# A change to a kernel

A Trainium2 kernel in raw Bass. Each change is traced through the code before it is run; then its result is given, and at the end why.

## The inputs

The reference program's inputs, by name, type and shape:

~~~text
x: float32 [1, 2048, 256]
ctx_1024: float32 [1, 1601, 256]
mask_1x1xSxS2_ik0: int32 [1, 1, 2048, 1601]
L0_attn_Wq: float32 [256, 256]
L0_attn_Wk: float32 [256, 256]
L0_attn_Wv: float32 [256, 256]
L0_attn_q_gamma: float32 [16]
L0_attn_q_beta: float32 [16]
L0_attn_k_gamma: float32 [16]
L0_attn_k_beta: float32 [16]
L0_attn_Wo: float32 [256, 256]
L0_attn_bo: float32 [256]
L0_xattn_Wq: float32 [256, 256]
L0_xattn_bq: float32 [256]
L0_xattn_Wk: float32 [256, 256]
L0_xattn_bk: float32 [256]
L0_xattn_Wv: float32 [256, 256]
L0_xattn_bv: float32 [256]
L0_xattn_Wo: float32 [256, 256]
L0_xattn_bo: float32 [256]
L0_ffn_weight: float32 [256, 256]
L0_ffn_bias: float32 [256]
L1_attn_w_attn: float32 [768, 256]
L1_attn_b_attn: float32 [768]
L1_attn_w_proj: float32 [256, 256]
L1_attn_b_proj: float32 [256]
L1_attn_w_fc: float32 [1024, 256]
L1_attn_b_fc: float32 [1024]
L1_attn_w_mlp_proj: float32 [256, 1024]
L1_attn_b_mlp_proj: float32 [256]
L1_xattn_q_w: float32 [256, 256]
L1_xattn_q_b: float32 [256]
L1_xattn_k_w: float32 [256, 256]
L1_xattn_k_b: float32 [256]
L1_xattn_v_w: float32 [256, 256]
L1_xattn_v_b: float32 [256]
L1_xattn_o_w: float32 [256, 256]
L1_xattn_o_b: float32 [256]
L1_ffn_gate_w: float32 [8, 256]
L1_ffn_gate_bias: float32 [8]
L1_ffn_w1: float32 [8, 512, 256]
L1_ffn_w2: float32 [8, 256, 512]
L1_ffn_w3: float32 [8, 512, 256]
L1_ffn_sw1: float32 [512, 256]
L1_ffn_sw2: float32 [256, 512]
L1_ffn_sw3: float32 [512, 256]
~~~

## The kernel

This version passes the check below. Parts that the changes do not touch are left out, as marked.

~~~python
from contextlib import ExitStack, contextmanager
import numpy as np
import concourse.bass as bass
from concourse import mybir
F32 = mybir.dt.float32
BF16 = mybir.dt.bfloat16
F16 = mybir.dt.float16
F32R = mybir.dt.float32r
I32 = mybir.dt.int32
I16 = mybir.dt.int16
FP8 = mybir.dt.float8e4
ALU = mybir.AluOpType
# ... lines 13 to 16 left out
S = 2048
S2 = 1601
D = 256
H = 16
HD = D // H
# ... lines 22 to 25 left out
HALF = S // 2
KQ = HD * 3
# ... lines 28 to 36 left out
MASKED = -float(2 ** 30)
# ... lines 38 to 44 left out
def phase(nc):
# ... lines 46 to 49 left out
    def sem(name):
        assert len(sems) < PHASE_SEMAPHORES
        sems.append(nc.alloc_semaphore(name=f"{name}_{number}", num=first + len(sems)))
        return sems[-1]
# ... lines 54 to 58 left out
    def __init__(self, eng, sem, start=0):
        self.eng, self.sem, self.n = eng, sem, start
# ... lines 61 to 64 left out
def attention_phase(nc, e, keys, causal, masked, loads, query, key, value, ahead, projection, normed, eps, kept=None,
# ... lines 66 to 68 left out
    slots = []
    for kt, (a, n) in enumerate(k_tiles):
        for half in range(2):
            first = max(0, a - half * HALF) if causal else 0
            if first < HALF:
                slots.append((kt, n, half, first, causal and a // HALF == half, half == 1))
    ns = len(slots)
    units = []
    for t in range(NT):
        cut = tiles((t + 1) * P, CH) if causal else tiles(keys, -(-keys // -(-keys // CH)))
        units += [(t, i, a, w, causal and a + w == (t + 1) * P) for i, (a, w) in enumerate(cut)]
    nu = len(units)
    pieces_max = max(u[1] for u in units) + 1
    M_BANKS, S_FIRST, O_BANK, P_SLOTS = 3, 3, 7, 4
# ... lines 83 to 88 left out
    last_wide = max(i for i, job in enumerate(work) if job[-1] == CH)
    front = ([("cut", i) for i in range(last_wide)] + [("value", t) for t in range(led)]
             + [("cut", i) for i in range(last_wide, len(work))] + [("value", t) for t in range(led, nk)])
    place = {item: f for f, item in enumerate(front)}
    width = [HALF - slot[3] for slot in slots]
    lead = (0.46 if masks_ahead else 0.36 if causal else 0.28 if not masked else 0.21) * sum(width)
    turn = max(n for n in range(ns) if sum(width[n + 1:ns - 2]) >= lead)
    ring = list(range(turn + 1, ns)) + list(range(turn + 1))
# ... lines 97 to 100 left out
    before = {n: share[ring[i - 1]] if i else 0 for i, n in enumerate(ring)}
    early_units = share[ns - 1]
    with ExitStack() as held, phase(nc) as sem:
# ... lines 104 to 106 left out
        stacks = [held.enter_context(nc.sbuf_tensor(f"stack{i}_{number}", [P, 2 * S], F16))[:, :] for i in range(3)]
# ... lines 108 to 111 left out
        s_ready, exp_done, pv_done = sem("s_ready"), sem("exp_done"), sem("pv_done")
# ... lines 113 to 125 left out
        rec_in = [sem(f"rec_in{c}") for c in range(NC)]
        biased, o_weights_in, sums_spread, inverted = sem("biased"), sem("o_weights_in"), sem("sums_spread"), sem("inverted")
        last_scaled, summed, measured, rooted = sem("last_scaled"), sem("summed"), sem("measured"), sem("rooted")
        last_in = [sem(f"last_in{i}") for i in range(2)]
        centre, normed_sem, counted, added = (sem(n) for n in ("centre", "normed", "counted", "added"))
        turned_back, fetched, weights_in = sem("turned_back"), sem("fetched"), sem("weights_in")
        ahead_in = sem("ahead_in")
        if masks_ahead:
            mask_chain, mask_in = sem("mask_chain"), [sem(f"mask_in{i}") for i in range(2)]
        if select:
            selected = sem("selected")
        v_weights, v_source, v_bias = value
        O_PS = e.ps[:, O_BANK, :]
        heads_out = [slots_memory[:, c * S:(c + 1) * S] for c in range(NC)]
        at = NC * S
        w_out = slots_memory[:, at:at + NC * D].rearrange("p (k n) -> p k n", k=NC)
        at += NC * D
        sums = [slots_memory[:, at + c * P:at + c * P + P] for c in range(NC)]
        last_row, shift = sums[0], e.shift
        rec = [stacks[1 + c].bitcast(F32) for c in range(NC)]
        rows_of, heads_of = (P, P - HD), (slice(0, 8), slice(8, H - 1))
        residual = e.x_nat if kept is None else kept
        PAIR_BANKS = (1, 2, 3, 4, 5, 6, O_BANK, 0)
        OPENED = 4
        of_O = e.osb[(H - 1) % 2]
        def out_bank(t):
            return e.ps[:, PAIR_BANKS[t // 2], (t % 2) * D:(t % 2) * D + D]
# ... lines 153 to 158 stand in the diff
        def front_bank(item):
            return e.ps[:, S_FIRST + place[item] % FRONT, :]
        def store(eng, i):
            job, dst, o, a, n = work[i]
            eng.wait_ge(high, i + 1)
            eng.wait_ge(low, i + 1)
            eng.dma_start(dst[8 * o:8 * o + 8, :, :, a:a + n].rearrange("h d s t -> (h d) s t"),
                          parts[:, i % SLOTS, :, 0:n]).then_inc(stored[i % SLOTS], 16)
        def stored_until(eng, count):
            for j in range(SLOTS):
                eng.wait_ge(stored[j], 16 * len(range(j, count, SLOTS)))
        def quarter(j, rows=32):
            return slice(32 * j, 32 * j + rows)
        def group_rows(stack, g, row, rows):
            return stack[g * ROWS + row:g * ROWS + row + rows, :]
        def place_last(eng, half, some):
            eng.wait_ge(last_scaled, 2 * half + 2)
            eng.wait_ge(scaled, 2 * NC)
            two = slice(2 * half, 2 * half + 2)
            for j in some:
                eng.dma_start(heads_out[1][7:P:8, :].rearrange("d (b j c) -> d b j c", j=4, c=P)[:, two, j, :],
                              of_O[quarter(j, HD), :].rearrange("d (b c) -> d b c", c=P)[:, two, :]).then_inc(last_in[half], 16)
        with nc.Block() as block:
            @block.sync
            def _(sp):
                def load(h):
                    b = h % 3
                    if keys % P and h < 3:
                        sp.wait_ge(pads_set, b + 1)
                    if h >= 3:
                        sp.wait_ge(s_ready, (h - 2) * ns)
                    for row, (k_part, q_part) in zip(range(0, KQ, HD), ((0, 0), (0, 1), (1, 0))):
                        for g in range(2):
                            sp.dma_start(group_rows(ks[b], g, row, HD)[:, 0:keys], e.kd[h, :, k_part, 0:keys]).then_inc(stack_in[b], 16)
                            sp.dma_start(group_rows(qs[b], g, row, HD), e.qd[h, :, q_part, :]).then_inc(stack_in[b], 16)
                def set_units(b):
                    if keys % P:
                        sp.wait_ge(pads_set, b + 1)
                    for g in range(2):
                        sp.dma_start(group_rows(ks[b], g, KQ, KM - KQ), e.units).then_inc(units_in, 16)
                def place_max(h):
                    b = h % 3
                    sp.wait_ge(max_chain, MAX_STEPS * (h + 1))
                    if h:
                        sp.wait_ge(max_in, 32 * h)
                    sp.dma_start(e.md.rearrange("s t (b c) -> b (s t) c", b=4), e.mturn).then_inc(max_out, 16)
                    sp.wait_ge(max_out, 16 * (h + 1))
                    for g in range(2):
                        sp.dma_start(group_rows(qs[b], g, KQ, KM - KQ), e.md.rearrange("s t c -> s (t c)")).then_inc(max_in, 16)
                def keep_out(h):
                    sp.wait_ge(o_copied, h + 1)
                    src = e.osb[h % 2]
                    sp.dma_start(e.sd[h].rearrange("(b j c) -> j b c", j=4, c=P),
                                 src[HD:P:32, :].rearrange("j (b c) -> j b c", c=P)).then_inc(o_out[h % 2], 16)
                    for j in range(4):
                        sp.dma_start(heads_out[h // 8][h % 8:P:8, :].rearrange("d (b j c) -> d b j c", j=4, c=P)[:, :, j, :],
                                     src[quarter(j, HD), :].rearrange("d (b c) -> d b c", c=P)).then_inc(o_out[h % 2], 16)
                def heads_stored(count):
                    for b in range(2):
                        sp.wait_ge(o_out[b], 80 * len(range(b, count, 2)))
                def load_sums(c):
                    heads_stored(heads_of[c].stop)
                    if c:
                        sp.wait_ge(parts_set, 5)
                    sp.dma_start(sums[c][0:rows_of[c]], e.sd[heads_of[c]].rearrange("h (a n) -> (h a) n", n=P)).then_inc(sums_in, 16)
                def store_inverse(c):
                    sp.wait_ge(rec_made, c + 1)
                    sp.dma_start(e.rd[8 * c:8 * c + 8].rearrange("h (a n) -> (h a) n", n=P), sums[c]).then_inc(rec_out, 16)
                def load_inverse(c):
                    sp.wait_ge(rec_out, 16 * (c + 1))
                    sp.wait_ge(s_ready, (14 + c) * ns)
                    for a in range(0, S, HALF):
                        src = e.rd[8 * c:8 * c + 8, a:a + HALF].unsqueeze(0).broadcast_to([HD, 8, HALF])
                        sp.dma_start(rec[c][:, a:a + HALF], src).then_inc(rec_in[c], 16)
                for dst, src in loads:
                    sp.dma_start(dst, src).then_inc(loaded, 16)
                for dst, src in ahead:
                    sp.dma_start(dst, src).then_inc(ahead_in, 16)
                if reach_of is not None:
                    for c in range(NC):
                        sp.dma_start(stacks[1 + c].bitcast(F32)[:, 0:S2], reach_of[c * P:(c + 1) * P, :]).then_inc(reach_in, 16)
                set_units(0)
                for i in range(0, len(work), 2):
                    store(sp, i)
                    if i == n_first + 2:
                        stored_until(sp, n_first)
                        load(0)
                stored_until(sp, len(work))
                if reach_of is not None:
                    sp.wait_ge(reaches, NC)
                for b in (1, 2):
                    set_units(b)
                load(1)
                for c in range(NC):
                    sp.dma_start(w_out[:, c, :], projection[c * P:(c + 1) * P].rearrange("(h d) o -> d h o", d=HD)).then_inc(o_weights_in, 16)
                place_max(0)
                for h in range(H):
                    if h + 2 < H:
                        load(h + 2)
                    if h:
                        keep_out(h - 1)
                    if h == 14:
                        load_inverse(0)
                    if h + 1 < H:
# ... lines 263 to 268 left out
                    elif h == 11:
# ... lines 270 to 273 left out
                for half in range(2):
                    place_last(sp, half, (0, 1))
                if later:
                    sp.wait_ge(later_in, 16 * len(later))
                sp.wait_ge(ahead_in, 16 * len(ahead))
                sp.wait_ge(pv_done, H * nk)
# ... lines 280 to 291 left out
            def _(pool):
# ... lines 293 to 297 left out
                pool.wait_ge(ahead_in, 16 * len(ahead))
                if v_bias:
                    if loads:
                        pool.wait_ge(loaded, 16 * len(loads))
                    shift = e.bv_row.rearrange("p (h d) -> p h d", h=H)
                    for t, (a, n) in enumerate(k_tiles):
# ... lines 304 to 312 left out
                if masks_ahead:
# ... lines 314 to 322 left out
                    stages = [e.mask_stage[:, i * HALF:(i + 1) * HALF] for i in range(2)]
                    read_by = []
                    def fetch(i):
                        name, t, rows, cut = pieces[i]
# ... lines 327 to 329 left out
                        nc.gpsimd.dma_start(stages[i % 2].bitcast(I32)[0:rows, 0:end - start],
                                            e.d[name][t * P:t * P + rows, start:end]).then_inc(mask_in[i % 2], 16)
                    fetch(0)
                    for i, (name, t, rows, cut) in enumerate(pieces):
# ... lines 334 to 336 left out
                        for a, n in cut:
                            stage = stages[i % 2][0:rows, a - cut[0][0]:a - cut[0][0] + n]
                            if name == "mask":
                                chain.link(nc.gpsimd.tensor_scalar(e.mask_add[:, t, a:a + n], stage.bitcast(I32), 0.0, MASKED,
                                                                   ALU.is_equal, ALU.mult))
                            else:
                                chain.link(nc.gpsimd.tensor_scalar(stage, stage.bitcast(I32), 0.0, None, ALU.is_equal))
                                chain.link(nc.gpsimd.tensor_copy(e.mask_one[0:rows, t, a:a + n], stage, saturate=False))
                        read_by.append(chain.n)
                if select:
                    for h in range(H):
                        for n, (kt, rows, half, first, diagonal, last) in enumerate(slots):
                            if diagonal:
                                pool.wait_ge(exp_done, h * ns + n + 1)
                                crossed = e.prob[(h * nk + kt) % P_SLOTS][:, kt * P:(kt + 1) * P]
                                nc.gpsimd.affine_select(crossed, crossed, [[1, P]], ALU.is_ge, 0.0, base=0,
# ... lines 353 to 356 left out
                    pool.wait_ge(weights_in, 16 * 4)
                    scale_weights(nc, e, scale_next)
            @block.scalar
            def _(act):
                def copy_out(h):
                    act.wait_ge(pv_done, (h + 1) * nk)
                    if h >= 2:
                        act.wait_ge(o_out[h % 2], 80 * (h // 2))
                    nc.scalar.activation(e.osb[h % 2], O_PS, ACT.Copy).then_inc(o_copied, 1)
                def cut_high(i):
                    (w, bias, src), dst, o, a, n = work[i]
                    act.wait_ge(front_made, place["cut", i] + 1)
                    if i >= SLOTS:
                        act.wait_ge(stored[i % SLOTS], 16 * (i // SLOTS))
                    nc.scalar.activation(parts[:, i % SLOTS, 0, 0:n], front_bank(("cut", i))[:, 0:n], ACT.Identity,
                                         bias=0.0 if bias is None else bias[:, o:o + 1]).then_inc(high, 1)
                if loads:
                    act.wait_ge(loaded, 16 * len(loads))
                for kind, i in front:
                    if kind == "cut":
                        cut_high(i)
                    else:
                        n = k_tiles[i][1]
                        act.wait_ge(front_made, place[kind, i] + 1)
                        source = front_bank((kind, i))[0:n, 0:D].rearrange("p (h d) -> p h d", h=H)
                        nc.scalar.activation(e.values[0:n, i, :, 0:HD], source, ACT.Copy).then_inc(v_kept, 1)
                for h in range(H):
                    for n, (kt, rows, half, first, diagonal, last) in enumerate(slots):
                        g = h * ns + n
                        tile = h * nk + kt
                        act.wait_ge(s_ready, g + 1)
                        if tile >= P_SLOTS:
                            act.wait_ge(pv_done, tile - P_SLOTS + 1)
                        nc.scalar.activation(e.prob[tile % P_SLOTS][0:rows, half * HALF + first:(half + 1) * HALF],
                                             S_PS(g)[0:rows, first:HALF], ACT.Exp,
                                             scale=e.exp_scale[0:rows, layer:layer + 1]).then_inc(exp_done, 1)
                        if n == 0 and h:
                            copy_out(h - 1)
                copy_out(H - 1)
                nc.scalar.activation(e.std, e.eps5.broadcast_to([P, NT]), ACT.Sqrt).then_inc(rooted, 1)
                act.wait_ge(rooted, 1)
                for half in range(2):
                    place_last(act, half, (2, 3))
                for g in range(NT // 4):
                    four = slice(4 * g, 4 * g + 4)
                    act.wait_ge(measured, g + 1)
                    nc.scalar.activation(e.std[:, four], e.mv[:, four, 1], ACT.Sqrt, bias=eps).then_inc(rooted, 1)
                    if kept is not None and g < OPENED // 2:
                        for t in range(4 * g, 4 * g + 4, 2):
                            both = e.ps[:, PAIR_BANKS[t // 2], :].rearrange("p (t c) -> p t c", t=2)
                            nc.scalar.activation(kept[:, t:t + 2, :], both, ACT.Copy)
                    act.wait_ge(centre, 2 * g + 2)
                    for t in range(4 * g, 4 * g + (4 if g < 3 else 2)):
                        nc.scalar.activation(normed[:, t, :], total(t), ACT.Identity, scale=e.rstd[:, t:t + 1],
                                             bias=shift[:, t:t + 1]).then_inc(normed_sem, 1)
                    if g:
                        act.wait_ge(turned_back, 2 * g - 1)
                        nc.scalar.activation(e.xT[:, 0, (g - 1) * CH:g * CH], e.ps[:, PAIR_BANKS[2 * g - 2], :], ACT.Copy)
                act.wait_ge(turned_back, 2 * g + 1)
                nc.scalar.activation(e.xT[:, 0, g * CH:(g + 1) * CH], e.ps[:, PAIR_BANKS[2 * g], :], ACT.Copy)
            @block.tensor
            def _(pe):
# ... lines 419 to 422 left out
                def made(kind, i):
# ... lines 424 to 426 left out
                    if w is None:
                        for t in range(n // P):
                            at, place_of = bank[:, t * P:(t + 1) * P], a // P + t
                            rows = slice(place_of * 2 * D + src * D + o * P, place_of * 2 * D + src * D + (o + 1) * P)
                            nc.tensor.matmul(at, e.rot_own[:, rows], e.ident, start=True, stop=False)
# ... lines 432 to 445 left out
                def unit(h, u):
                    t, piece, a, w, diagonal = units[u]
                    g, b = h * nu + u, h % 3
                    if u == 0:
                        pe.wait_ge(stack_in[b], 192 * (h // 3 + 1))
                    if g >= M_BANKS:
                        pe.wait_ge(unit_used, g - M_BANKS + 1)
                    bank, first = e.ps[:, g % M_BANKS, :], g % 2 * ROWS
                    rows = slice(first, first + KQ)
                    for j in range(4):
                        last = nc.tensor.matmul(bank[quarter(j), 0:w], qs[b][rows, t * P + 32 * j:t * P + 32 * j + 32],
                                                ks[b][rows, a:a + w], start=True, stop=True)
                    last.then_inc(unit_ready, 1)
                def scores(h, n):
                    kt, rows, half, first, diagonal, _ = slots[n]
                    diagonal = diagonal and not select
                    g, b = h * ns + n, h % 3
                    if n == 0:
                        pe.wait_ge(max_in, 32 * (h + 1))
                    if g >= 2:
                        pe.wait_ge(exp_done, g - 1)
                    groups = -(-rows // 32)
                    for bank in range(2):
                        lo, hi = max(first, bank * CH), (bank + 1) * CH
                        if lo >= hi:
                            continue
                        crossed = diagonal and lo == first
                        at = bank * ROWS
# ... lines 474 to 489 stand in the diff
                        for j in range(-(-rows // 32)):
                            last = nc.tensor.matmul(S_PS(g)[quarter(j), lo:hi], e.big16[0:rows, quarter(j)],
                                                    e.mask_one[0:rows, kt, half * HALF + lo:half * HALF + hi],
                                                    start=False, stop=True)
                    last.then_inc(s_ready, 1)
                def product(h, n):
                    kt, rows, _, _, _, _ = slots[n]
                    tile = h * nk + kt
                    pe.wait_ge(exp_done, h * ns + n + 1)
                    if select:
                        pe.wait_ge(selected, tile + 1)
                    if kt == 0 and h:
                        pe.wait_ge(o_copied, h)
                    if tile == 0 and v_bias:
                        pe.wait_ge(v_shifted, nk)
                    weights = e.prob[tile % P_SLOTS].rearrange("p (b j q) -> p b j q", j=4, q=P)
                    for j in range(4):
                        b0 = max(0, -(-(kt - j) // 4)) if causal else 0
                        if b0 == 4:
                            continue
                        end = kt == (12 + j if causal else nk - 1)
                        last = nc.tensor.matmul(O_PS[quarter(j, HD + 1), b0 * P:CH], e.values[0:rows, kt, h, :],
                                                weights[0:rows, b0:4, j, :], start=(kt == 0), stop=end)
                    last.then_inc(pv_done, 1)
                def open_totals(t):
                    bank = e.ps[:, PAIR_BANKS[t // 2], :]
                    nc.tensor.matmul(bank, e.ident, residual[:, t:t + 2, :].rearrange("p t c -> p (t c)"), start=True, stop=False)
# ... lines 517 to 544 left out
                for u in range(all_units):
                    unit(u // nu, u % nu)
# ... lines 547 to 554 left out
                for n in range(2):
                    scores(0, n)
                    if masked:
                        mask_scores(0, n)
                for h in range(H):
                    for n in range(ns):
                        if n + 2 < ns:
                            scores(h, n + 2)
                        elif h + 1 < H:
                            scores(h + 1, n + 2 - ns)
                        turned = h + (1 if n <= turn else 2)
                        now = range(before[n], share[n]) if turned < H else range(0)
                        middle = -(-len(now) // 2)
                        for u in now[:middle]:
                            unit(turned, u)
                        if masked and h * ns + n + 2 < H * ns:
                            mask_scores(h + (n + 2) // ns, (n + 2) % ns)
                        if slots[n][5]:
                            product(h, n)
                        for u in now[middle:]:
                            unit(turned, u)
                pe.wait_ge(o_weights_in, 16 * NC)
                pe.wait_ge(biased, NT)
                pe.wait_ge(unit_used, H * nu)
                pe.wait_ge(scaled, NC)
                open_totals(0)
                pe.wait_ge(o_copied, H)
                pe.wait_ge(parts_set, 6)
                nc.tensor.matmul(e.ps[:, 0, :], last_row, of_O, start=True, stop=True).then_inc(sums_spread, 1)
                pe.wait_ge(exp_done, H * ns)
# ... lines 585 to 601 left out
            def _(dve):
                def cut_low(i):
                    (w, bias, src), dst, o, a, n = work[i]
                    bank = front_bank(("cut", i))[:, 0:n]
                    dve.wait_ge(high, i + 1)
                    if bias is None:
                        nc.vector.tensor_tensor(parts[:, i % SLOTS, 1, 0:n], bank, parts[:, i % SLOTS, 0, 0:n],
                                                ALU.subtract).then_inc(low, 1)
                    else:
                        nc.vector.scalar_tensor_tensor(out=parts[:, i % SLOTS, 1, 0:n], in0=bank, scalar=bias[:, o:o + 1],
                                                       in1=parts[:, i % SLOTS, 0, 0:n], op0=ALU.add,
                                                       op1=ALU.subtract).then_inc(low, 1)
                def unit(h, u):
                    t, piece, a, w, diagonal = units[u]
                    g = h * nu + u
                    dve.wait_ge(unit_ready, g + 1)
                    src = e.ps[:, g % M_BANKS, 0:w]
                    dst = e.mpart[h % 2][:, t, piece:piece + 1]
                    if diagonal:
                        if g >= 3:
                            dve.wait_ge(unit_used, g - 2)
                        nc.vector.tensor_tensor_reduce(out=e.scrap[:, t % 3, 0:w], in0=src, in1=e.scrap[:, 3, CH - w:CH],
                                                       scale=1.0, scalar=-3.0e38, op0=ALU.add, op1=ALU.max,
                                                       accum_out=dst).then_inc(unit_used, 1)
                    elif masked:
                        if g >= 4:
                            dve.wait_ge(unit_used, g - 3)
                        nc.vector.tensor_tensor_reduce(out=e.scrap[:, g % 4, 0:w], in0=src, in1=e.mask_add[:, t, a:a + w],
                                                       scale=1.0, scalar=-3.0e38, op0=ALU.add, op1=ALU.max,
# ... lines 631 to 636 stand in the diff
                        dve.wait_ge(unit_used, (h + 1) * nu)
                        made = nc.vector.tensor_reduce(e.mfin, e.mpart[h % 2][:, :, 0:pieces_max], AX, ALU.max)
                    else:
                        dve.wait_ge(max_chain, MAX_STEPS * h + step)
                    if step == 1:
                        made = nc.vector.tensor_scalar(e.mrest, e.mfin, -1.0 / MAX_UNITS[1], None, ALU.mult)
                    elif step == 2:
                        made = nc.vector.tensor_scalar(high, e.mrest, MAX_UNITS[1] / MAX_UNITS[0], None, ALU.mult)
                    elif step == 3:
                        made = nc.vector.scalar_tensor_tensor(out=low, in0=high, scalar=-MAX_UNITS[0] / MAX_UNITS[1], in1=e.mrest,
                                                              op0=ALU.mult, op1=ALU.add)
                    elif step == 4:
                        if h:
                            dve.wait_ge(max_out, 16 * h)
                        made = nc.vector.transpose(e.mturn, e.mneg)
                    made.then_inc(max_chain, 1)
                def reach(c):
                    if c == 0:
                        dve.wait_ge(reach_in, 16 * NC)
                    nc.vector.tensor_reduce(e.reach[:, c:c + 1], stacks[1 + c].bitcast(F32)[:, 0:S2], AX, ALU.max,
                                            apply_absolute_value=True).then_inc(reaches, 1)
                def scale_ahead():
                    chain = Chain(dve, scale_chain)
                    dve.wait_ge(reaches, NC + 1)
                    bounds, up, down = (m[:, :, 1:4] for m in (e.bounds, e.up, e.down))
                    product, bias = (e.reach[:, a:a + 6].rearrange("p (k i) -> p k i", k=2) for a in (2, 8))
                    chain.link(nc.vector.tensor_tensor(e.reach[:, 0:1], e.reach[:, 0:1], e.reach[:, 1:2], ALU.max))
# ... lines 664 to 673 left out
                def scale(c):
                    dve.wait_ge(rec_in[c], 16 * NC)
                    for a in range(0, S, HALF):
                        nc.vector.tensor_tensor(heads_out[c][:, a:a + HALF], heads_out[c][:, a:a + HALF],
                                                rec[c][:, a:a + HALF], ALU.mult).then_inc(scaled, 1)
                def invert_last(b):
                    if b == 0:
                        dve.wait_ge(sums_spread, 1)
                    turn = e.scrap_last[:, b * P:(b + 1) * P]
                    nc.vector.reciprocal(turn, e.ps[:, 0, chunks[b]]).then_inc(inverted, 1)
                    dve.wait_ge(inverted, b + 1)
                    nc.vector.tensor_tensor(of_O[:, chunks[b]], of_O[:, chunks[b]], turn, ALU.mult).then_inc(last_scaled, 1)
# ... lines 686 to 701 left out
                    nc.vector.scalar_tensor_tensor(out=shift[:, four], in0=e.mv[:, four, 0], scalar=-1.0, in1=e.rstd[:, four],
                                                   op0=ALU.mult, op1=ALU.mult).then_inc(centre, 1)
                def keep_turned(g):
                    dve.wait_ge(turned_back, 2 * g + 2)
                    nc.vector.tensor_copy(e.xT[:, 1, g * CH:(g + 1) * CH], e.ps[:, PAIR_BANKS[2 * g + 1], :])
                if keys % P:
                    for b in range(3):
                        nc.vector.memset(ks[b][:, keys:nk * P], 1.0).then_inc(pads_set, 1)
                for m in e.mpart:
                    nc.vector.memset(m, -3.0e38).then_inc(parts_set, 1)
                nc.vector.memset(e.values[:, :, :, HD], 1.0).then_inc(parts_set, 1)
                nc.vector.memset(O_PS, 0.0).then_inc(parts_set, 1)
                if causal:
                    nc.vector.memset(e.scrap[:, 3, 0:CH - P], 0.0).then_inc(diagonal_set, 1)
                    nc.vector.tensor_copy(e.scrap[:, 3, CH - P:], e.upper16).then_inc(diagonal_set, 1)
                if loads:
                    dve.wait_ge(loaded, 16 * len(loads))
                for i in range(len(work)):
                    cut_low(i)
                    if reach_of is not None and i in (5, 7):
                        reach((i - 5) // 2)
                dve.wait_ge(parts_set, 4)
                if causal:
                    dve.wait_ge(diagonal_set, 2)
                for u in range(nu):
                    unit(0, u)
                for h in range(1, H):
# ... lines 729 to 735 stand in the diff
                            nc.vector.memset(sums[1], 1.0).then_inc(parts_set, 1)
# ... lines 737 to 742 stand in the diff
                invert(1)
                scale(1)
                chunks = [slice(b * P, (b + 1) * P) for b in range(4)]
                for b in range(4):
                    invert_last(b)
                measure(0)
                centre_of(0)
                measure(1)
                centre_of(1)
                measure(2)
                centre_of(2)
                keep_turned(0)
                measure(3)
                centre_of(3)
                for t in range(NT - 2, NT):
                    dve.wait_ge(centre, 8)
                    nc.vector.tensor_scalar(normed[:, t, :], total(t), e.rstd[:, t:t + 1], shift[:, t:t + 1],
                                            ALU.mult, ALU.add).then_inc(normed_sem, 1)
                for g in range(1, 4):
                    keep_turned(g)
def to_powers(nc, chain, bounds, up, down, factor):
    chain.link(nc.vector.tensor_scalar(up.bitcast(I32), bounds.bitcast(I32), 0x7F800000, None, ALU.bitwise_and))
    chain.link(nc.vector.tensor_scalar(up, up, factor, LEAST_UP, ALU.mult, ALU.max))
    chain.link(nc.vector.reciprocal(down, up))
def scale_weights(nc, e, number):
    for i, bias in enumerate((e.bq_col, e.bk_col)):
        weights, factor = e.w_a[:, :, i * D:(i + 1) * D], e.down[:, i, number:number + 1]
        nc.gpsimd.tensor_scalar(weights, weights, factor, None, ALU.mult)
        nc.gpsimd.tensor_scalar(bias, bias, factor, None, ALU.mult)
def rope_phase(nc, e, more, arena_end, product_names, bias_names):
    G = 4
    N = G * 2 * H
    groups = NT // G
    ROW = G * 2 * D
    with phase(nc) as sem, nc.sbuf_tensor(f"turning_{nc.next_id()}", [P, 4 * ROW + 4 * P], F32) as turning:
# ... lines 778 to 788 left out
        later += [(wide[:, i * P:(i + 1) * P], e.d[n]) for i, n in enumerate(("masked", "upper"))]
# ... lines 790 to 796 left out
        biases = [(bias_cols[:, 6 * k + 2 * i:6 * k + 2 * i + 2], src) for i, pair in enumerate(bias_names) for k, src in enumerate(pair)]
        def ps_rows(g):
            return e.ps[:, (g % 2) * G:(g % 2) * G + G, :].rearrange("p t (r d) -> p (t r) d", d=HD)
        def heads(ap, g):
            return ap[:, g * ROW:(g + 1) * ROW].rearrange("p (r h d) -> p r h d", h=H, d=HD)
        def table(ap, g, dims):
            rows = ap.rearrange("p t a d -> p (t a) d")[:, 2 * G * g:2 * G * (g + 1), dims]
            return rows.unsqueeze(2).broadcast_to([P, 2 * G, H, dims.stop - dims.start])
        low, high = slice(0, HD // 2), slice(HD // 2, HD)
        factors = e.factors
        with nc.Block() as block:
            @block.sync
            def _(sp):
                for i, name in enumerate(("L0_attn_Wq", "L0_attn_Wk")):
                    sp.dma_start(e.w_a[:, :, i * D:(i + 1) * D], e.d[name].rearrange("(k p) o -> p k o", p=P)).then_inc(w_in, 16)
                for g, (a, n) in enumerate(tiles(S, CH)):
# ... lines 813 to 815 left out
                for k in range(2):
                    for i, pair in enumerate(product_names):
# ... lines 818 to 827 left out
            def _(pe):
# ... lines 829 to 840 left out
            def _(act):
# ... lines 842 to 846 left out
                for g in range(groups):
# ... lines 848 to 855 left out
                    if g == 1:
                        act.wait_ge(tables, 2)
                        for half in range(2):
                            some = slice(half * NT, (half + 1) * NT)
# ... lines 860 to 862 left out
            def _(pool):
# ... lines 864 to 881 left out
            def _(dve):
# ... lines 883 to 888 left out
                nc.vector.tensor_reduce(e.r_inv[0][:, 0:NC * 2 * H], per_head, AX, ALU.add).then_inc(inverse, 1)
                dve.wait_ge(inverse, 1)
                nc.vector.scalar_tensor_tensor(out=per_head, in0=e.r_inv[0][:, 0:NC * 2 * H].unsqueeze(2).broadcast_to([P, NC * 2 * H, HD]),
# ... lines 892 to 924 left out
                def rotate(g):
# ... lines 926 to 928 left out
                    own, pairs = heads(y[g % 2], 0), y[g % 2].rearrange("p (r h d two) -> p r h d two", h=H, d=HD // 2, two=2)
                    nc.vector.tensor_tensor(heads(e.rot_own, g), own, table(e.rot_cos, g, slice(0, HD)), ALU.mult).then_inc(rotated, 1)
# ... lines 931 to 944 left out
                for i, dst in enumerate((e.big16, e.upper16)):
                    nc.vector.tensor_copy(dst, wide[:, i * P:(i + 1) * P])
                nc.vector.tensor_copy(e.lower16.rearrange("p k c -> p (k c)"), wide[:, 2 * P:])
def fp8_phase(nc, e, prefetch, scale_next):
    groups = NT // 4
    with phase(nc) as sem:
# ... lines 951 to 972 left out
        with nc.Block() as block:
            @block.sync
            def _(sp):
# ... lines 976 to 984 left out
            def _(pool):
# ... lines 986 to 990 left out
            def _(pe):
# ... lines 992 to 1009 left out
                def turn(g):
# ... lines 1011 to 1022 left out
                for g in range(groups):
                    turn(g)
            @block.scalar
            def _(act):
# ... lines 1027 to 1048 left out
            def _(dve):
# ... lines 1050 to 1060 left out
                def quantise(which_pair):
                    two = []
                    for i, (src, dst, which) in enumerate(pairs[which_pair]):
                        n = src.shape[1]
                        two.append((src, dst, which, e.v_quant[i][:, 0:n], e.m_quant[i][:, 0:n]))
                    def both(step):
                        for k, piece in enumerate(two):
# ... lines 1068 to 1136 left out
def mlp_phase(nc, e, eps, prefetch, scale_next):
    nf = FF // P
    with phase(nc) as sem:
        up_ready, act_done, down_ready, ahead, ahead_chain = (sem(n) for n in (
            "up_ready", "act_done", "down_ready", "ahead", "ahead_chain"))
# ... lines 1142 to 1145 left out
        with nc.Block() as block:
# ... lines 1147 to 1150 left out
            def _(sp):
# ... lines 1152 to 1158 left out
            def _(pool):
                chain = Chain(pool, ahead_chain)
                for t in range(NT):
                    chain.link(nc.gpsimd.tensor_tensor(e.x_nat[:, t, :], e.x_nat[:, t, :], e.middle[:, t, :], ALU.add))
                    nc.gpsimd.tensor_tensor(e.x_nat[:, t, :], e.x_nat[:, t, :], e.b_row, ALU.add).then_inc(ahead, 1)
# ... lines 1164 to 1166 left out
            def _(pe):
# ... lines 1168 to 1186 left out
                def turn(g):
# ... lines 1188 to 1196 left out
                for i, (a, n) in enumerate(chunks):
# ... lines 1198 to 1200 left out
                turn(0)
                turn(1)
                down(len(chunks) - 1)
                turn(2)
                turn(3)
            @block.scalar
            def _(act):
# ... lines 1208 to 1239 left out
            def _(dve):
                def measure(g, some):
                    for t in range(4 * g + some.start, 4 * g + some.stop):
                        dve.wait_ge(down_ready, t + 1)
                        dve.wait_ge(ahead, t + 1)
# ... lines 1245 to 1278 left out
def moe_phase(nc, e):
# ... lines 1280 to 1284 left out
    with phase(nc) as sem, nc.sbuf_tensor(f"w2_{nc.next_id()}", [P, E * ni * D], F32) as w2_memory, \
# ... lines 1286 to 1315 left out
        with nc.Block() as block:
            shape3, shape4 = [P, NT, E], [P, NT, E, E]
            @block.sync
            def _(sp):
# ... lines 1320 to 1349 left out
            def _(pool):
# ... lines 1351 to 1377 left out
            def _(pe):
# ... lines 1379 to 1494 left out
            def _(act):
# ... lines 1496 to 1510 left out
                for i in range(PAIR_TILES + 1):
                    if i < PAIR_TILES:
# ... lines 1513 to 1515 left out
                        elif i == 0:
# ... lines 1517 to 1546 left out
            def _(dve):
                chain = Chain(dve, chain_sem)
                def gate_step(n):
                    spread = [P, 2, NT, E]
                    rival, own = e.g_b.unsqueeze(2).broadcast_to(shape4), e.g_b.unsqueeze(3).broadcast_to(shape4)
# ... lines 1552 to 1561 left out
                    elif n == 1:
                        chain.link(nc.vector.tensor_tensor(e.g_eq, rival, own, ALU.is_equal))
                        chain.link(nc.vector.tensor_tensor(pairs, pairs, e.below.unsqueeze(1).broadcast_to([P, NT, E * E]), ALU.mult))
                        chain.link(nc.vector.tensor_tensor(e.g_gt, rival, own, ALU.is_gt))
                    elif n == 2:
# ... lines 1567 to 1571 left out
                    elif n == 3:
# ... lines 1573 to 1586 left out
                    elif n == 4:
# ... lines 1588 to 1597 left out
                    elif n <= 6:
                        half = slice((n - 5) * NT, (n - 4) * NT)
                        of_slot = [P, NT, P]
                        nc.vector.tensor_tensor(slot_is[:, half, :], e.slot_numbers.unsqueeze(1).broadcast_to(of_slot),
                                                e.place_slot16[:, half].unsqueeze(2).broadcast_to(of_slot),
                                                ALU.is_equal).then_inc(rows_set, 1)
                    elif n == 7:
# ... lines 1605 to 1612 left out
                    elif n == 8:
# ... lines 1614 to 1649 left out
                for c in range(2):
                    for i in range(2 if c == 0 else 0, ni):
# ... lines 1652 to 1654 left out
                        elif c == 0 and i == ni - 1:
# ... lines 1656 to 1658 left out
                        elif c and i < 3:
# ... lines 1660 to 1729 left out
def build(nc, dram, out):
    e = Env()
    e.d, e.out = dram, out
    with ExitStack() as ctx, ExitStack() as early:
        def sb(name, cols, dt=F32, rows=P, until=ctx):
            return until.enter_context(nc.sbuf_tensor(name, [rows, cols], dt))[:, :]
        def dr(name, shape, dt):
            return nc.dram_tensor(name, shape, dt, kind="Internal").ap()
        e.qd, e.kd = (dr(n, (H, HD, 2, S), F16) for n in ("q_parts", "k_parts"))
        e.md, e.units = dr("max_parts", (2, NT, P), F16), dr("max_units", (2, S), F16)
        e.xd, e.yd = dr("tokens", (S, D), F32), dr("pairs_out", (2 * S, D), F32)
        e.sd, e.rd = dr("sums", (H, S), F32), dr("sums_inverse", (H, S), F32)
# ... lines 1742 to 1748 left out
        values = sb("vall", NT * H * (HD + 1))
        e.vall = natural(values[:, 0:NT * D])
        e.values = values.rearrange("p (t h d) -> p t h d", t=NT, h=H)
# ... lines 1752 to 1787 left out
        e.mask_one = arena[:, at:at + NT2 * S // 4].bitcast(FP8).rearrange("p (t n) -> p t n", t=NT2)
# ... lines 1789 to 1811 left out
        e.hT = [take(FF // P * CH).rearrange("p (f n) -> p f n", n=CH) for _ in range(2)]
# ... lines 1813 to 1833 left out
        e.pair_h = [take_v(INTER) for _ in range(2)]
        e.pair_hT = [take_v(INTER).rearrange("p (i n) -> p i n", n=P) for _ in range(2)]
# ... lines 1836 to 1840 left out
        e.g_p, e.g_b = (take_v(NT * E).rearrange("p (t x) -> p t x", t=NT) for _ in range(2))
        e.chosen, e.chosen_of = (take_v(2 * NT * E).rearrange("p (s t x) -> p s t x", s=2, t=NT) for _ in range(2))
# ... lines 1843 to 1848 left out
        e.place_tile, e.place_slot = (take_v(2 * NT).bitcast(I32) for _ in range(2))
        e.place_tile16, e.place_slot16 = (take_v(NT).bitcast(BF16) for _ in range(2))
# ... lines 1851 to 1854 left out
        e.token_rows, e.pair_row, e.pair_missing = (take_v(PAIR_TILES) for _ in range(3))
# ... lines 1856 to 1859 left out
        def expert_loads():
# ... lines 1861 to 1864 left out
            loads += [(dst, dram[name][E * rows:NE * rows, :].rearrange("(k p) o -> p k o", p=P))
                      for dst, name, rows in ((e.sw1, "moe_w1", D), (e.sw3, "moe_w3", D), (e.sw2, "moe_w2", INTER))]
# ... lines 1867 to 1881 left out
        def cross(names, masked, layer, later=(), prefetch=()):
            wo, bo = names[6:]
            attention_phase(nc, e, S2, False, masked, [],
# ... lines 1885 to 1922 left out
def constants():
    f = np.float32
    rows, cols = np.arange(P)[:, None], np.arange(P)[None, :]
# ... lines 1926 to 1929 left out
    return {
        "ident": np.eye(P, dtype=f), "masked": f(MASKED) * np.eye(P, dtype=f),
        "upper": np.where(cols > rows, f(MASKED), f(0)),
        "lower": np.where(rows > cols, f(MASKED), f(0)),
# ... lines 1934 to 1964 left out
~~~

## The check

Each version is built for the chip and then run in the instruction-level simulator with its race detector on. The run must end, and the outputs must be finite and agree with the reference within bounds. A version can fail by a data race, a semaphore race, a deadlock, NaN or inf, wrong values, a read of memory that it has not written, or a refusal by the build. The simulator fills memory that was never written with NaN and refuses most reads of bytes that still belong to an earlier tile.

## Change 1, to the kernel above

~~~diff
--- before.py
+++ after.py
@@ -153,6 +153,8 @@
         def total(t):
             return out_bank(t) if t < 2 * OPENED else residual[:, t, :]
         MAX_STEPS = 5
+        by_dve = (2, 8, 14, 20) if masked else ()
+        scored = sem("scored") if masked else None
         def S_PS(g):
             first = S_FIRST + 2 * (g % 2)
             return e.ps[:, first:first + 2, :].rearrange("p a b -> p (a b)")
@@ -474,16 +476,20 @@
                         for j in range(groups):
                             last = nc.tensor.matmul(S_PS(g)[quarter(j), lo:hi], ks[b][at:at + KM, kt * P + 32 * j:kt * P + 32 * j + 32],
                                                     qs[b][at:at + KM, half * HALF + lo:half * HALF + hi],
-                                                    start=True, stop=not (crossed or masked))
+                                                    start=True, stop=not (crossed or masked and n not in by_dve))
                         if crossed:
                             for j in range(groups):
                                 own = at + 32 * (j % 2)
                                 last = nc.tensor.matmul(S_PS(g)[quarter(j), lo:lo + P], e.ident16[at:at + ROWS, own:own + 32],
                                                         e.lower16[at:at + ROWS, j // 2, :], start=False, stop=True)
-                    if not masked:
+                    if n in by_dve:
+                        last.then_inc(scored, 1)
+                    elif not masked:
                         last.then_inc(s_ready, 1)
                 def mask_scores(h, n):
                     kt, rows, half, first, diagonal, _ = slots[n]
+                    if n in by_dve:
+                        return
                     g = h * ns + n
                     for bank in range(2):
                         lo, hi = bank * CH, (bank + 1) * CH
@@ -631,6 +637,18 @@
                                                        accum_out=dst).then_inc(unit_used, 1)
                     else:
                         nc.vector.tensor_reduce(dst, src, AX, ALU.max).then_inc(unit_used, 1)
+                def mask_piece(h, i):
+                    n = by_dve[i]
+                    kt, rows, half, _, _, _ = slots[n]
+                    dve.wait_ge(scored, h * len(by_dve) + i + 1)
+                    nc.vector.scalar_tensor_tensor(out=S_PS(h * ns + n)[0:rows], in0=e.mask_one[0:rows, kt, half * HALF:(half + 1) * HALF],
+                                                   scalar=MASKED, in1=S_PS(h * ns + n)[0:rows], op0=ALU.mult, op1=ALU.add).then_inc(s_ready, 1)
+                def unit_of_step(h, u):
+                    for i, n in enumerate(by_dve):
+                        ahead = 1 if n - 2 <= turn else 2
+                        if h - ahead >= 0 and before[n - 2] == u:
+                            mask_piece(h - ahead, i)
+                    unit(h, u)
                 def finish_max(h, step):
                     high, low = (e.mneg[:, i * NT:(i + 1) * NT] for i in range(2))
                     if step == 0:
@@ -729,7 +747,7 @@
                     for u in range(nu):
                         if u < MAX_STEPS:
                             finish_max(h - 1, u)
-                        unit(h, u)
+                        unit_of_step(h, u)
                         if h == 1 and u == MAX_STEPS and reach_of is not None:
                             scale_ahead()
                         if h == 12 and u == MAX_STEPS:
@@ -737,6 +755,10 @@
                             invert(0)
                 for step in range(MAX_STEPS):
                     finish_max(H - 1, step)
+                for h in range(H - 2, H):
+                    for i, n in enumerate(by_dve):
+                        if h + (1 if n - 2 <= turn else 2) >= H:
+                            mask_piece(h, i)
                 scale(0)
                 nc.vector.tensor_copy(last_row.rearrange("p (j r) -> p j r", j=4),
                                       e.ident.rearrange("p (j r) -> p j r", j=4)[:, :, HD:HD + 1].broadcast_to([P, 4, P // 4])).then_inc(parts_set, 1)
~~~

### Trace

1. Hunks in diff order.
   - Setup: adds `by_dve = (2, 8, 14, 20) if masked else ()` and one semaphore, `scored`.
   - `scores`: for those slots the group closes with `stop=True`, and the last matmul increments `scored` instead of leaving `s_ready` to the mask matmuls.
   - `mask_scores`: returns at once for those slots.
   - DVE: new `mask_piece` reads `mask_one` (SBUF, FP8) and `S_PS(g)` (PSUM banks 3-4 or 5-6), writes `S_PS(g)`, and increments `s_ready`. `unit_of_step` calls it before a unit of the max work.
   - DVE head loop: `unit` becomes `unit_of_step`.
   - DVE tail: the remaining pieces run after the last `finish_max` and before `scale(0)`.

2. Sizes in the masked attention: `keys` = 1601, so there are 13 k tiles. Without causal cutting, `ns` = 26 and every width is 1024. `cut` has 4 pieces of at most 401, so `nu` = 64. `lead` is 0.21 * 26 * 1024, about 5591. `turn` is the largest n with (23 - n) * 1024 >= 5591, which gives 17. `ring` therefore starts at step 18 and ends at step 17.

3. Is the operand legal? Slots 2, 8, 14 and 20 are k tiles 1, 4, 7 and 10, half 0, each with 128 rows. `in0` is `[128, 1024]` in SBUF, `in1` is PSUM fp32, and the output is PSUM fp32. The Trainium skill's PSUM page allows one PSUM tensor input per VectorE instruction and 4-byte writes there; both hold. `mask_one * MASKED + score` supplies the additive mask.

4. Does `mask_piece` run exactly once per slot? The step numbers n - 2 are 0, 6, 12 and 18. The first three are at most 17, so `ahead` = 1; step 18 is `ring[0]`, so `before[18]` = 0 and `ahead` = 2.
   - h = 1: pieces (0,0), (0,1), (0,2).
   - h = 2: (0,3) at u = 0, then (1,0), (1,1), (1,2).
   - h = 15: (13,3), then (14,0), (14,1), (14,2).
   - Tail: (14,3), then all four of head 15.

   The `scored` targets rise 1, 2, 3, 4, and so on, matching PE order. The lines that compute `share` are left out; each `before` value must be below 64 for its call to occur. An even spread of 64 units over 26 steps would satisfy this.

5. Could DVE and PE block each other? PE at step n - 2 issues `scores(h, n)` before the units of that step, and DVE runs the piece before the first of those units. PE's earlier units need earlier `unit_used` values and, at u = 0, `stack_in`. In the tail, `finish_max(15, 4)` needs `max_out` at 240, which comes from head 14's `place_max` and not from the pending pieces. No cycle appears in the printed lines.

6. Is the mask present before DVE reads it? Pool writes `mask_one`; PE already consumed it in `mask_scores(0, 0)` before the head loop, and `scored` comes later on PE. The call that makes Pool write it (with `masks_ahead`) falls in left-out lines, so this rests on those writes being ordered before `mask_scores(0, 0)`.

7. `s_ready` now has two incrementing engines. ACT waits `act.wait_ge(s_ready, g + 1)`, a count that names slot g only if increments arrive in slot order. Does the increment for slot 2 always precede slot 3's?
   - Slot 1 before slot 2: PE's mask matmul for slot 1 is issued before `scores` of slot 2, PE matmuls complete in program order, and DVE waits on `scored`. This direction is ordered.
   - Slot 2 before slot 3: PE runs `scores(h, 3)` with `pe.wait_ge(exp_done, g - 1)`. For head 15, slot 3 has g = 393, so it needs `exp_done` >= 392, covering slots through 391, which is slot 1. Slot 2 (g = 392) is not included.

8. Can the max units supply the missing order? For earlier heads, PE's units wait `unit_used >= g - M_BANKS + 1`, and DVE does the piece before one of those units. With two or three units per step this may sometimes order the piece before the next slot's mask. In head 15, `turned` is 16 or 17, so `now` is `range(0)` and PE has no unit to wait on. The tail pieces give PE no other signal.

9. Hand run of head 15.
   - PE step 0: `scores(15, 2)` increments `scored`; `mask_scores(15, 2)` returns.
   - PE step 1: `scores(15, 3)` waits for `exp_done` 392, then `mask_scores(15, 3)` increments `s_ready`. It contains no wait in its printed lines. `product` of slot 1 follows it.
   - DVE meanwhile may still be waiting on `scored` or running the 1024-wide instruction on slot 2.

   Increments before this point cover slots 0 to 391, that is 392. ACT for slot 2 waits for 393. Either DVE's increment for slot 392 or PE's for slot 393 makes 393.

10. Consequence: with PE's increment first, ACT reads `S_PS(392)` (banks 3-4, since g is even) while DVE may be adding the mask there. The Trainium skill's PSUM page says ACT and DVE on one bank and quadrant collide. That data race follows from the ambiguous wait. The same shape occurs at slots 8/9, 14/15 and 20/21 of head 15, and at 20/21 of head 14, where `turned` is 16.

11. Other `s_ready` readers: SP waits for whole heads, such as `(14 + c) * ns`. The final slots 21 to 25 are PE's, and their later `exp_done` waits pull in slot 20, so those totals are less exposed. `scored` itself has only PE as incrementer and DVE as waiter. The semaphore bound `PHASE_SEMAPHORES` is not printed, and whether one more fits cannot be formed.

12. Weighing: arithmetic, coverage and operand rules close on the printed lines. The unclosed fault is `s_ready`, incremented by both PE and DVE with no order from slot 2's DVE increment to slot 3's PE increment in head 15. The ambiguity is structural on every schedule, while an actual PSUM overlap depends on timing. The forecast is a semaphore race on ACT's `s_ready` wait, with the data race on `S_PS` as its follow-on.

Verdict before the run: it fails with a semaphore race (chance of passing: 7 in 100).

### Result

The version failed with a semaphore race.

~~~text
SemaphoreRace: Activation (I-13884) waits for semaphore $207 s_ready_13215 >= 21, which can be met by DVE (I-28410) (incremented it to 21) and also by PE (I-16291) (incremented it to 22): on hardware the wait may pass after either.
~~~

## Trying a fix

Step 7 found it. Here `s_ready` >= 21 is head 0, slot 20: DVE's increment to 21 and PE's slot-21 increment to 22 are unordered, because `exp_done` >= 20 covers only slots 0 to 19. Each engine needs its own count: PE keeps `s_ready`, and DVE signals the added mask.

~~~diff
--- before.py
+++ after.py
@@ -155,5 +155,5 @@
         MAX_STEPS = 5
         by_dve = (2, 8, 14, 20) if masked else ()
-        scored = sem("scored") if masked else None
+        mask_added = sem("mask_added") if masked else None
         def S_PS(g):
             first = S_FIRST + 2 * (g % 2)
@@ -388,4 +388,6 @@
                         tile = h * nk + kt
                         act.wait_ge(s_ready, g + 1)
+                        if n in by_dve:
+                            act.wait_ge(mask_added, h * len(by_dve) + by_dve.index(n) + 1)
                         if tile >= P_SLOTS:
                             act.wait_ge(pv_done, tile - P_SLOTS + 1)
@@ -483,7 +485,5 @@
                                 last = nc.tensor.matmul(S_PS(g)[quarter(j), lo:lo + P], e.ident16[at:at + ROWS, own:own + 32],
                                                         e.lower16[at:at + ROWS, j // 2, :], start=False, stop=True)
-                    if n in by_dve:
-                        last.then_inc(scored, 1)
-                    elif not masked:
+                    if n in by_dve or not masked:
                         last.then_inc(s_ready, 1)
                 def mask_scores(h, n):
@@ -641,7 +641,7 @@
                     n = by_dve[i]
                     kt, rows, half, _, _, _ = slots[n]
-                    dve.wait_ge(scored, h * len(by_dve) + i + 1)
+                    dve.wait_ge(s_ready, h * ns + n + 1)
                     nc.vector.scalar_tensor_tensor(out=S_PS(h * ns + n)[0:rows], in0=e.mask_one[0:rows, kt, half * HALF:(half + 1) * HALF],
-                                                   scalar=MASKED, in1=S_PS(h * ns + n)[0:rows], op0=ALU.mult, op1=ALU.add).then_inc(s_ready, 1)
+                                                   scalar=MASKED, in1=S_PS(h * ns + n)[0:rows], op0=ALU.mult, op1=ALU.add).then_inc(mask_added, 1)
                 def unit_of_step(h, u):
                     for i, n in enumerate(by_dve):
~~~

`s_ready` now rises once per slot, in slot order, from PE alone, and `mask_added` rises from DVE alone. ACT waits for both at slots 2, 8, 14 and 20, so its `exp_done` still protects the banks PE reuses. The semaphore count is that of the failing version, and whole-head waits keep their totals. The remaining risk is a left-out line: the order of the mask writes, the unit shares, or a hidden reuse of `mask_one`. A pass is likely. Chance of passing: 86 in 100.

The patched version passed the check.

The run confirms that the patched version meets every part of the check; it was not run on a chip. The patch cures the fault: PE alone raises `s_ready`, in slot order, and DVE's piece has its own count, for which ACT waits. DVE still does the pieces, and no wait is added on PE; only `scored` is dropped, since `s_ready` serves DVE. No hunk was tested alone. A count for each engine is one cure, not a need: one shared count would also do if PE's next increment were ordered after DVE's.

## Why change 1 failed

The rule comes from the message: a counted wait that either of two unordered increments can meet is refused. Before the change PE alone raised `s_ready`, and its matmuls complete in program order.

A chip could be harmed (not run): if PE increments first, ACT's Exp may read scores not yet masked while DVE may be writing them, a collision the Trainium skill's PSUM page says yields an error and wrong data.

The trace in hindsight. Step 7 decided it: two engines increment `s_ready`, and slot n + 1's scores wait only for slot n - 1's exponent. Recounted, the numbers of steps 2, 4, 7, 9 and 10 hold. Step 1's "or 5-6" never arises for a piece: `ns` is 26 and every slot in `by_dve` is even, so g is even and only banks 3-4 are used.

Steps 8 and 9 argued the case in head 15, where `now` is empty; the message names head 0, slot 20. Step 8's "may sometimes order the piece" left that head open. There the piece precedes `unit(2, 0)`, and PE learns of that unit only at `unit(2, 3)`, where g = 131 waits for `unit_used` >= 129. The message shows that slot 21's increment is not ordered after DVE's, so that wait does not come in time; the `share` lines that place it are left out.

Step 2's 0.21 (which takes `masks_ahead` as false), step 4's `before` bound, step 6's order of the mask writes and step 11's semaphore limit rested on left-out lines. Step 6's PE reads before the loop cover k tile 0 only, while the first piece reads tile 1. The patched version, with as many semaphores as the failing one, passed, so they fit and no deadlock arose. Step 10's bank race is gone there: ACT waits on `mask_added`.

To carry over. When a change moves some increments of a counted semaphore to another engine, check for each wait that every increment it does not count is ordered after the wait, or after the increments it counts; reuse waits such as `exp_done` may reach only the slot before.
